# A change to a kernel

A Trainium2 kernel in raw Bass. Each change is traced through the code before it is run; then its result is given, and at the end why.

## The kernel

This version passes the check below. Parts that the changes do not touch are left out, as marked.

~~~python
from contextlib import ExitStack
import concourse.bass as bass
from concourse import mybir
ALU = mybir.AluOpType
ACT = mybir.ActivationFunctionType
F32 = mybir.dt.float32
BF16 = mybir.dt.bfloat16
F16 = mybir.dt.float16
U32 = mybir.dt.uint32
I32 = mybir.dt.int32
AX = mybir.AxisListType
P = 128
BIG = 1e30
EPS = 1e-5
def flamingo_block(nc, x_d, ctx_d, gx_d, gf_d, gate_d, exp_d, out_d):
    B, T, C = x_d.shape
    S = ctx_d.shape[1]
    E = gate_d.shape[0]
    CH = C // P
    NT = B * T // P
    GT = 4
    NG = NT // GT
    GW = GT * P
    GB = NG // B
    ORDER = [b * GB + g for g in (0, GB - 1, 1, GB - 2) for b in range(B)]
    SM = P
# ... lines 27 to 35 stand in the diff
    W1 = W + 1
    TW = W1 + 5
    WORD = TW // 2 - 1
# ... lines 39 to 46 stand in the diff
    NC = -(-NS // CS)
# ... lines 48 to 53 left out
    SR3 = 96
    K = 2
    TB = NT // B
    KT = K * TB
    JT = KT + E - 1
    assert B == 2 and T >= P
    NX = GT
    UX = 4
    UY = 8
    UP = 2
    AHEAD = 11
    SEQ = [(0, j) for j in range(AHEAD)]
# ... lines 66 to 70 left out
    IDS, PARTS = 1, 3
    SETS = IDS + PARTS + 1
    LAST = E + 1
    G = E + 1
    x2_d = [nc.dram_tensor(f"x2_rows{b}", (T, C), F32, kind="Internal").ap() for b in range(B)]
    dist_d = nc.dram_tensor("dist_rows", (ROWS, T), F32, kind="Internal").ap()
    stop_d = nc.dram_tensor("stops", (P, NS), F32, kind="Internal").ap()
    with ExitStack() as ctx:
        def sb(name, shape, dt=F32):
            return ctx.enter_context(nc.sbuf_tensor(name, shape, dt))
        def sem(name):
            return ctx.enter_context(nc.semaphore(name))
        psum = ctx.enter_context(nc.psum_tensor("psum", [P, 8, 512], F32))
        x = sb("tokens", [P, NT, C])
        big = sb("big", [P, CH, B * T])
# ... lines 86 to 94 stand in the diff
        half = NT * C // 2
# ... lines 96 to 117 left out
        columns = sb("columns", [P, W], BF16)
# ... lines 119 to 122 left out
        turnm, turnr = early[:, 0:HP], early[:, HP:2 * HP]
# ... lines 124 to 127 left out
        (cls, size, per, base, leave, inner, edge, outer, blk, sign, offs, offj, starts, inlane, jv, jcol) = (
            lv[:, k:k + 1] for k in range(16))
        last = sb("last_rows", [P, NB])
        flips = sb("flips", [P, P // 2])
        aab = sb("aab", [P, B])
# ... lines 133 to 136 left out
        cgx = sb("ctx_gate", [P, B, G])
# ... lines 138 to 144 stand in the diff
        side = sb("side", [P, B])
# ... lines 146 to 149 left out
        bigtile = prow[32:32 + PAD, :].bitcast(F32)[:, 0:T]
        ident = sb("ident", [P, P])
# ... lines 152 to 163 stand in the diff
        eps = sb("eps", [P, 1])
        gates = sb("gates", [P, 2])
# ... lines 166 to 179 stand in the diff
        stopr = work[:, 0:2, :].rearrange("p k c -> p (k c)")[:, 0:2 * (P + 160)].rearrange("p (k r) -> p k r", k=2)
        dsq, dst = work[:, 0:2, :], work[:, 2:4, :]
        gwT = sb("gwT", [P, CH, G])
        sc = sb("sc", [P, 4, NT])
        ssq, sd2 = bb, auxs
# ... lines 185 to 191 stand in the diff
            .rearrange("p (t e) -> p t e", e=E) for k in range(2))
        order = rf[:, NT * E + TB * G + 2 * TB * E:NT * E + TB * G + 3 * TB * E].rearrange("p (e t) -> p e t", e=E)
        tops = rf[:, NT * E + TB * G + 3 * TB * E:NT * E + TB * G + 3 * TB * E + 3 * TB].rearrange(
# ... lines 195 to 198 left out
        more = af[:, 2 * N:2 * N + E * TB]
# ... lines 200 to 215 left out
        sl = NT * E + TB * G + 3 * TB * E + 3 * TB
# ... lines 217 to 229 left out
        earlier = sb("earlier", [P, P], BF16)
        onesq = sb("onesq", [P, P], BF16)
        keep = aTf[:, C + JT * KT // 2:C + JT * KT // 2 + N]
        full = sb("full", [P, TB])
        tiles = sb("tiles", [P, JT])
# ... lines 235 to 256 left out
        s_x = [sem(f"x_in{g}") for g in range(NG)]
        s_ctx = sem("ctx_in")
        s_ctr = sem("ctx_rest_in")
        s_gates = sem("gates_in")
        s_pad = sem("pads_out")
        s_const = sem("consts")
        s_pc = sem("pool_chain")
        s_vc = sem("dve_chain")
# ... lines 265 to 285 stand in the diff
        s_do = [sem(f"dist_out{i}") for i in range(2)]
# ... lines 287 to 293 left out
        s_code = sem("codes_laid")
# ... lines 295 to 301 left out
        s_w = [sem(f"expert_in{i}") for i in range(2)]
# ... lines 303 to 306 left out
        s_gc = sem("gate_centred")
        s_gt2 = sem("gate_turned")
        s_gwc = sem("gateT_copied")
        s_cg = sem("ctx_gate_summed")
# ... lines 311 to 319 stand in the diff
        s_fill = sem("entries_filled")
# ... lines 321 to 363 left out
        exp_v = exp_d.rearrange("e (k p) c -> e p k c", p=P)
        def seg(b, h):
            return PAD + (2 * b + h) * SEG
        def skewed(b, h, s0, n):
            row = seg(b, h) - (NB - 1) + s0
            at = dist_d[row:row + n, (NB - 1) * W:NB * W]
            return bass.AP(at.tensor, at.offset, [[T - W, NB], [T, n], [1, W]])
        def tile_of(t):
            return x[:, bass.ds(t, 1), :].rearrange("p o c -> p (o c)")
        def column_of(a, t, j):
# ... lines 374 to 381 stand in the diff
        SQUARED = [[], [], [16, 17], [18, 19], [20, 21, 22], [23, 24, 25], [26, 27], [28, 29, 30], [31]]
# ... lines 383 to 386 left out
        def bank(t):
# ... lines 388 to 393 stand in the diff
            for k in range(2 * B + 1):
                sp.dma_start(dist_d[k * SEG:k * SEG + PAD, :], bigtile[:, :]).then_inc(s_pad, 16)
            def distances_out(u):
                b, h, g = UNITS[u]
                at = (GB - 1 - g if h else g) * GW
                sp.wait_ge(s_dd, u + 1)
# ... lines 400 to 406 stand in the diff
                    sp.wait_ge(s_row, (k - DR + 1) * CS)
                for h in range(2):
                    for b in range(B):
# ... lines 410 to 428 stand in the diff
                sp.dma_start(x[:, GT * g:GT * g + GT, :], x_v[g]).then_inc(s_x[g], 16)
            sp.wait_ge(s_stop, 2)
            sp.dma_start(stop_d[:, :], stops[:, :]).then_inc(s_so, 16)
            sp.wait_ge(s_so, 16)
            for h in range(2):
                for b in range(B):
                    q = (2 * h + b) * NB
                    at = stop_d[q:q + 1, 0 if h else NB - 1:NS]
# ... lines 437 to 454 left out
            for g in range(GB, NG):
                sp.wait_ge(s_x1, GT * (g + 1))
                sp.dma_start(out_v[g], x[:, GT * g:GT * g + GT, :]).then_inc(s_out[g], 16)
        @block.gpsimd
# ... lines 459 to 464 stand in the diff
            nc.gpsimd.memset(zeros[:, :], 0.0).then_inc(s_const, 1)
            nc.gpsimd.memset(onesq[:, :], 1.0).then_inc(s_pc, 1)
            nc.gpsimd.iota(lanei[:, 0:1], [[0, 1]], base=0, channel_multiplier=1).then_inc(s_const, 1)
# ... lines 468 to 484 left out
            for b in range(B):
                cols = flips[:, b * NB:(b + 1) * NB]
                nc.gpsimd.affine_select(out=cols, in_=cols, compare_op=ALU.not_equal, fill=1.0,
                                        base=1 - P // 2 - (b + 1) * NB, pattern=[[1, NB]],
                                        channel_multiplier=1).then_inc(s_const, 1)
            for q in range(2 * B):
                if q:
                    pool.wait_ge(s_pc, 6 + q)
                nc.gpsimd.affine_select(out=last[:, :], in_=last[:, :], compare_op=ALU.not_equal, fill=1.0,
                                        base=1 - (q + 1) * NB, pattern=[[1, NB]], channel_multiplier=1).then_inc(
# ... lines 495 to 509 stand in the diff
                           allow_small_or_imprecise_dtypes=True).then_inc(s_late, 1)
# ... lines 511 to 522 stand in the diff
                n += 1
                pool.wait_ge(s_ctxv, n)
                for p0, p1 in (((0, SR3),), ((32, 64), (64, SR3)), ((64, SR3),))[k]:
                    nc.gpsimd.tensor_copy(srs[p0:p1, :, 0:C], ar[p0:p1, :, :]).then_inc(s_ctxv, 1)
                    n += 1
                    pool.wait_ge(s_ctxv, n)
                if k < 2:
# ... lines 530 to 532 left out
                    nc.gpsimd.tensor_tensor(ar[p0:SR3, :, :], ar[p0:SR3, :, :], srs[p0:SR3, :, 0:C],
                                            ALU.subtract).then_inc(s_ctxv, 1)
                    n += 2
                    pool.wait_ge(s_ctxv, n)
# ... lines 537 to 542 stand in the diff
            nc.gpsimd.tensor_copy(itab[:, :, TW - 1], along(base)).then_inc(s_tabk, 1)
# ... lines 544 to 548 left out
            pool.wait_ge(s_cgc, 3)
            nc.gpsimd.iota(tilen[:, :, :], [[1, JT], [0, KT]], base=0, channel_multiplier=0,
                           allow_small_or_imprecise_dtypes=True).then_inc(s_late, 1)
            nc.gpsimd.iota(keep[:, :], [[0, E], [1, KT]], base=0, channel_multiplier=0,
# ... lines 553 to 559 stand in the diff
                n += 1
                pool.wait_ge(s_cgp, n)
                for p0, p1 in (((0, SR3),), ((32, 64), (64, SR3)), ((64, SR3),))[k]:
                    nc.gpsimd.tensor_copy(srs[p0:p1, :, C:C + G], cgr[p0:p1, :, :]).then_inc(s_cgp, 1)
# ... lines 564 to 621 left out
        def _(v):
            chain = [0]
            def link(ins):
                chain[0] += 1
                ins.then_inc(s_vc, 1)
# ... lines 627 to 633 stand in the diff
            for k in range(3):
# ... lines 635 to 646 left out
                link(v.memset(outer[q * NB:q * NB + 1, :], BIG))
# ... lines 648 to 691 stand in the diff
# ... lines 692 to 709 left out
# ... lines 710 to 717 stand in the diff
# ... lines 718 to 747 left out
            def spread(ap, dims):
                return bass.AP(ap.tensor, ap.offset, [ap.ap[0]] + dims)
# ... lines 750 to 808 left out
            link(v.tensor_scalar(y, owns, per, CODE, ALU.mult, ALU.subtract))
            v.tensor_scalar(ok, y, 0.0, None, ALU.is_gt)
            link(v.tensor_scalar(z, y, sign, offs, ALU.mult, ALU.add))
# ... lines 812 to 820 stand in the diff
            v.tensor_copy(stopr[hl, 1, H - 1:H], jcol[hl, :])
            v.tensor_copy(stopr[hi, 1, H + 1:S], stopr[hi, 0, H:S - 1])
            link(v.tensor_copy(stopr[hi, 1, H:H + 1], jcol[hi, :]))
            for k in range(2):
                ins = v.tensor_copy(stopr[:, k, 160:160 + SR3].rearrange("p (j r) -> p j r", j=3)[:, :, 0:SR],
# ... lines 826 to 834 left out
            def cells(b, half, between=lambda: None):
# ... lines 836 to 844 left out
# ... lines 845 to 851 stand in the diff
            def lnk(ins):
                ln[0] += 1
                ins.then_inc(s_gt, 1)
# ... lines 855 to 861 left out
            def scales(b):
                ts = slice(b * TB, (b + 1) * TB)
                v.wait_ge(s_sd2, b + 1)
                lnk(v.reciprocal(rs2[:, ts], sd2[:, ts]))
                v.tensor_tensor(sc[:, 0, ts], sc[:, 0, ts], rs2[:, ts], ALU.mult).then_inc(s_dif, 1)
# ... lines 867 to 873 stand in the diff
                lnk(v.tensor_tensor(logit[:, :, :], ug[:, :, 0:E], xgs[:, ts, :], ALU.add))
                v.scalar_tensor_tensor(nm2[:, ts], ug[:, :, E], -1.0, mv[:, ts, 0], ALU.mult,
                                       ALU.subtract).then_inc(s_m2, 1)
# ... lines 877 to 1023 left out
# ... lines 1024 to 1030 stand in the diff
                              ctx_d[:, SM:S, :].rearrange("b p c -> p b c")).then_inc(s_ctr, 16)
            act.dma_start(gates[:, 0:1], bass.AP(gx_d.tensor, gx_d.offset, [[0, P], [1, 1]])).then_inc(s_gates, 16)
            act.dma_start(gates[:, 1:2], bass.AP(gf_d.tensor, gf_d.offset, [[0, P], [1, 1]])).then_inc(s_gates, 16)
            def roots(i):
                g = ORDER[i]
                act.wait_ge(s_stat, GT * (i + 1))
                if i == 0:
                    act.wait_ge(s_eps, 1)
                nc.scalar.activation(std[:, GT * g:GT * g + GT], mv[:, GT * g:GT * g + GT, 1], ACT.Sqrt,
                                     bias=eps[:, 0:1]).then_inc(s_std, 1)
            def context_turned(n):
# ... lines 1042 to 1065 stand in the diff
                                     accum_out=gmean[:, :]).then_inc(s_gc, 1)
                act.wait_ge(s_gc, 1)
# ... lines 1068 to 1085 stand in the diff
                if h:
# ... lines 1087 to 1139 stand in the diff
                got = psum[0:G, 3, 0:B * S]
                nc.scalar.mul(cgT[:, :, 0:SM], got.rearrange("p (b r) -> p b r", b=B)[:, :, 0:SM],
                              tgates[0:G, 0:1]).then_inc(s_cgc, 1)
                for b in range(B):
                    rest = psum[0:G, 3, b * S + SM:b * S + SM + 1]
                    nc.scalar.mul(cgT[:, b, SM:SM + SR3].rearrange("p (k r) -> p k r", k=3)[:, :, 0:SR],
                                  bass.AP(rest.tensor, rest.offset, [rest.ap[0], [0, 3], [1, SR]]),
                                  tgates[0:G, 0:1]).then_inc(s_cgc, 1)
# ... lines 1148 to 1155 stand in the diff
            def table(c):
# ... lines 1157 to 1161 left out
            def keep_last(s):
# ... lines 1163 to 1165 left out
                    act.wait_ge(s_mm, 2 * (m - MR + 1))
# ... lines 1167 to 1173 stand in the diff
                table(c)
# ... lines 1175 to 1243 left out
            for n in range(NSEQ):
# ... lines 1245 to 1258 left out
                if n == len(SQUARED) - 1:
# ... lines 1260 to 1349 stand in the diff
                    pe.wait_ge(s_w[e % 2], 16 * (e // 2 + 1))
                if n >= 2:
                    pe.wait_ge(s_wc, n - 1)
                for k in range(GT):
                    ins = nc.tensor.transpose(psum[:, n % 2, k * P:(k + 1) * P],
# ... lines 1355 to 1368 left out
            def keep_last(s):
# ... lines 1370 to 1373 left out
                nc.tensor.matmul(psum[0:P // 2, 7, 0:W], flips[:, :], mrow[:, m % MR, :],
# ... lines 1375 to 1382 stand in the diff
                            rows = aT[:, b, c, 0:H] if h == 0 else aT[:, b, c, H:S][:, ::-1]
                            ins = nc.tensor.matmul(psum[0:G, 3, b * S + h * H:b * S + (h + 1) * H], gwT[:, c, :], rows,
                                                   start=(c == 0), stop=(c == CH - 1))
                ins.then_inc(s_cg, 1)
            def ctx_gate_turn():
                pe.wait_ge(s_cgc, 3)
                for b in range(B):
                    nc.tensor.transpose(psum[:, 3, 320 + b * G:320 + (b + 1) * G], cgT[:, b, 0:SM], ident[0:G, 0:G])
# ... lines 1391 to 1402 stand in the diff
                    keep_last(s)
# ... lines 1404 to 1408 left out
# ... lines 1409 to 1417 stand in the diff
                                ident[0:P // 2, 0:P // 2]).then_inc(s_bestp, 1)
# ... lines 1419 to 1421 left out
            for a, at in enumerate((0, 160)):
                for k in range(2):
                    lo = (2 * a + k) * B
                    ins = nc.tensor.matmul(psum[:, 4, lo:lo + B], stopr[:, k, at:at + P], side[:, :],
                                           start=True, stop=True)
            ins.then_inc(s_end, 1)
# ... lines 1428 to 1434 stand in the diff
                    pe.wait_ge(s_p, 2 * (t // (TB // 2) + 1))
# ... lines 1436 to 1438 left out
                to = (t % TB) * 3 * G
# ... lines 1440 to 1544 left out
_OUTS = [((2, 2048, 512), 'float32')]
# ... lines 1546 to 1561 left out
    got = tuple(r.results[0][f"out_{i}_dram"] for i in range(len(_OUTS)))
    return got[0]
~~~

## The check

Each version is built for the chip and then run in the instruction-level simulator with its race detector on. The run must end, and the outputs must be finite and agree with the reference within bounds. A version can fail by a data race, a semaphore race, a deadlock, NaN or inf, wrong values, a read of memory that it has not written, or a refusal by the build. The simulator fills memory that was never written with NaN and refuses most reads of bytes that still belong to an earlier tile.

## Change 1, to the kernel above

~~~diff
--- before.py
+++ after.py
@@ -27,9 +27,7 @@
     SR = S - SM
     H = S // 2
     assert S == 2 * H and GB == 4
-    UNITS = [(b, g // 2, g) for g in (0, 3, 1, 2) for b in range(B)]
-    UNITS += [(b, h, g) for h, g in ((0, 2), (1, 1)) for b in range(B)]
-    UNITS += [(b, h, g) for h, g in ((0, 3), (1, 0)) for b in range(B)]
+    UNITS = [(i % B, h, ORDER[i] % GB) for i in range(NG) for h in range(2)]
     NU = len(UNITS)
     NB = 32
     W = T // NB
@@ -39,8 +37,7 @@
     NS = H + NB - 1
     PAD = NB
     HP = 80
-    GP = 96
-    HG = GP + E
+    SG = S + E
     SEG = HP + PAD
     ROWS = 2 * B * SEG + PAD
     CS = 8
@@ -86,9 +83,6 @@
         xT = big
         expT = big[:, :, :].rearrange("p c n -> p (c n)").rearrange("p (e c d) -> p e c d", e=E, c=CH)
         prow = sb("prow", [P, 2 * B * T], BF16)
-        BK = 3 * B * GT
-        bbT = prow[0:BK, 0:NG // 2 * P].rearrange("p (j n) -> p j n", n=P)
-        pick = prow[0:BK, NG // 2 * P:NG // 2 * P + B * GT * HP].rearrange("p (k m) -> p k m", m=HP)
         pmain = prow[:, 0:B * T].rearrange("p (b t) -> p b t", b=B)
         prest = prow[:, B * T:2 * B * T].rearrange("p (b t) -> p b t", b=B)
         flat = x[:, :, :].rearrange("p t c -> p (t c)")
@@ -138,7 +132,6 @@
         cgr = sb("ctx_gate_rest", [SR3, B, G])
         gmean = sb("gate_means", [P, 1])[64:64 + E, :]
         stops = flat[:, half + (2 * NS + 1) * TW // 2:half + (2 * NS + 1) * TW // 2 + NS]
-        xg = prow[GP:HG, :].bitcast(F32)
         gw = prow[64:64 + E, :].bitcast(F32)[:, 0:C]
         cgT = flat[0:G, dlo + DR * CS * W1:dlo + DR * CS * W1 + B * (SM + SR3)].rearrange("p (b r) -> p b r", b=B)
         assert B * (SM + SR3) <= C and dlo + DR * CS * W1 + C <= half and (2 * NS + 1) * TW // 2 + NS <= half
@@ -152,12 +145,13 @@
         ones = sb("ones", [1, P])
         am = sb("am", [P, B, C])
         ar = sb("ar", [P, B, C])
-        SA = H + HG
-        aTf = sb("aT", [P, max(B * CH * SA, C + JT * KT // 2 + K * TB * E)])
-        aT = aTf[:, 0:B * CH * SA].rearrange("p (b c n) -> p b c n", b=B, c=CH)
+        aTf = sb("aT", [P, max(B * CH * SG, C + JT * KT // 2 + K * TB * E)])
+        aT = aTf[:, 0:B * CH * SG].rearrange("p (b c n) -> p b c n", b=B, c=CH)
         junk = aTf[:, 0:C]
-        aam = sb("aam", [P, B])
-        aar = sb("aar", [SR, B])
+        cst = sb("ctx_stats", [P, 2, B, 6])
+        cmv = sb("ctx_moments", [P, 2, B, 2])
+        aa = sb("ctx_norms", [P, 2, B])
+        aam, aar = aa[:, 0, :], aa[0:SR, 1, :]
         auxs = sb("aux", [P, NT])
         sm = sb("sm", [P, B, 3, C + G], BF16)
         srs = sb("srs", [SR3, B, C + G], BF16)
@@ -166,14 +160,15 @@
         tgates = sb("tgates", [P, 2])
         stagef = sb("stage", [P, 2 * GT * C])
         stage = stagef[:, :].rearrange("p (h k c) -> p h k c", h=2, k=GT)
+        ctxc = stage[:, 0, :, :]
+        sq = stagef[:, GT * C:GT * C + 2 * GT * SG].rearrange("p (r k n) -> p r k n", r=2, k=GT)
         x2 = stagef[:, :].rearrange("p (n c) -> p n c", c=C)
         st6 = sb("st6", [P, NT, 6])
         mv = sb("mv", [P, NT, 2])
         std = sb("std", [P, NT])
         rstd = sb("rstd", [P, NT])
         bb = sb("bb", [P, NT])
-        bb3 = sb("bb_pieces", [P, NG // 2, BK])
-        bbp = sb("bb_piece", [P, 3, B, GT], BF16)
+        xgs = sb("x_gate", [P, NT, E])
         work = sb("work", [P, 4, GW])
         tmpq = work[:, 2, 0:3 * NS].rearrange("p (k s) -> p k s", k=3)
         held = work[:, 2:4, :].rearrange("p k c -> p (k c)").bitcast(F16).rearrange("p (k c) -> p k c", k=2)
@@ -185,7 +180,6 @@
         rs2 = sb("rs2", [P, NT])
         nm2 = sb("nm2", [P, NT])
         af, rf = (a[:, :, :].rearrange("p b c -> p (b c)") for a in (am, ar))
-        xgs = rf[:, 0:NT * E].rearrange("p (t e) -> p t e", e=E)
         ug = rf[:, NT * E:NT * E + TB * G].rearrange("p (t e) -> p t e", e=G)
         logit, seen = (
             rf[:, NT * E + TB * G + k * TB * E:NT * E + TB * G + (k + 1) * TB * E]
@@ -265,21 +259,20 @@
         s_ac = sem("act_chain")
         s_zero = sem("rest_rows_zeroed")
         s_ctxv = sem("ctx_parts")
+        s_ident = sem("identity_set")
+        s_cc = sem("ctx_centred")
+        s_aam = sem("ctx_norms")
         s_aab = sem("ctx_norms_turned")
-        s_aTz = sem("ctxT_tail_zeroed")
         s_eps = sem("eps_set")
         s_edge = sem("wave_border_set")
         s_aTp = sem("ctx_transposed")
         s_aT = sem("ctxT_copied")
         s_stat = sem("stats")
         s_std = sem("std")
-        s_xn = sem("xn")
-        s_bb = sem("bb")
         s_tr = sem("tr")
         s_tra = sem("tr_copied")
-        s_bbp = sem("bb_rows")
-        s_bbr = sem("bb_rows_copied")
-        s_pick = sem("bb_pick_set")
+        s_d1 = sem("products_by_token")
+        s_ev = sem("squares_by_token")
         s_d2 = sem("d2")
         s_dq = sem("dq")
         s_dd = sem("dd")
@@ -311,9 +304,7 @@
         s_cgw = sem("ctx_gate_weights")
         s_cgc = sem("ctx_gate_copied")
         s_cgp = sem("ctx_gate_pieces")
-        s_xgr = sem("x_gate_rows")
-        s_xg = sem("x_gate_turned")
-        s_xgs = sem("x_gate_scaled")
+        s_xgs = sem("x_gate_kept")
         s_lfill = sem("lane_numbers_laid")
         s_word = sem("word")
         s_next = sem("neighbour_word")
@@ -374,8 +365,10 @@
             return a[:, bass.ds(t, 1), j:j + 1].rearrange("p o c -> p (o c)")
         left = [min(q + 1, NB - 1) for q in range(NB)]
         right = [max(q - 1, 0) for q in range(NB)]
-        CONSTS = 17
-        TR = (0, 1, 5, 6)
+        CONSTS = 16
+        AHEADS = 4
+        TR = (0, 1, 2, 3)
+        AT = (4, 5, 6, 7)
         CG_AT = 0
         RING = (4, 5, 0, 1, 2, 3)
         AR = len(RING)
@@ -388,6 +381,7 @@
             return RING[t % AR] if t < TB else LATE[t - TB]
         @block.sync
         def _(sp):
+            sp.dma_start(am[:, :, :], ctx_d[:, 0:SM, :].rearrange("b p c -> p b c")).then_inc(s_ctx, 16)
             for g in ORDER:
                 sp.dma_start(x[:, GT * g:GT * g + GT, :], x_v[g]).then_inc(s_x[g], 16)
             sp.wait_ge(s_const, CONSTS)
@@ -400,7 +394,7 @@
                 sp.dma_start(dist_d[seg(b, h):seg(b, h) + HP, at:at + GW], dst[0:HP, u % 2, :]).then_inc(s_do[u % 2], 16)
             def chunk(k):
                 n = min(CS, NS - k * CS)
-                units = min(NU, 4 * (k + 1))
+                units = NU // 2 if k == 0 else NU
                 for i in range(2):
                     sp.wait_ge(s_do[i], 16 * (units // 2))
                 if k >= DR:
@@ -410,19 +404,15 @@
                         q = (2 * h + b) * NB
                         sp.dma_start(dring[q:q + NB, k % DR, 0:n, 1:W1], skewed(b, h, k * CS, n)).then_inc(
                             s_dr[k % DR], 16)
-            for u in range(7):
+            for u in range(NU // 2):
                 distances_out(u)
             sp.wait_ge(s_pad, 16 * (2 * B + 1))
-            sp.wait_ge(s_xn, GT * 7)
+            sp.wait_ge(s_tr, CH * (NG - 1))
+            sp.wait_ge(s_stat, GT * (NG - 1))
             chunk(0)
-            distances_out(7)
-            chunk(1)
-            for u in range(8, 12):
+            for u in range(NU // 2, NU):
                 distances_out(u)
-            chunk(2)
-            for u in range(12, NU):
-                distances_out(u)
-            for k in range(3, NC):
+            for k in range(1, NC):
                 chunk(k)
             sp.wait_ge(s_fill, len(FILLS))
             for g in range(GB):
@@ -459,6 +449,9 @@
         def _(pool):
             nc.gpsimd.memset(ar[0:SR3, :, :], 0.0).then_inc(s_zero, 1)
             nc.gpsimd.memset(ident[:, :], 0.0).then_inc(s_pc, 1)
+            pool.wait_ge(s_pc, 1)
+            nc.gpsimd.affine_select(out=ident[:, :], in_=ident[:, :], compare_op=ALU.not_equal, fill=1.0, base=0,
+                                    pattern=[[-1, P]], channel_multiplier=1).then_inc(s_ident, 1)
             for a in (turnm, turnr, flips, last):
                 nc.gpsimd.memset(a[:, :], 0.0).then_inc(s_pc, 1)
             nc.gpsimd.memset(ones[:, :], 1.0).then_inc(s_const, 1)
@@ -495,15 +488,6 @@
                     s_pc if q < 2 * B - 1 else s_const, 1)
             nc.gpsimd.affine_select(out=earlier[:, :], in_=onesq[:, :], compare_op=ALU.is_gt, fill=0.0, base=0,
                                     pattern=[[1, P]], channel_multiplier=-1).then_inc(s_const, 1)
-            nc.gpsimd.affine_select(out=ident[:, :], in_=ident[:, :], compare_op=ALU.not_equal, fill=1.0, base=0,
-                                    pattern=[[-1, P]], channel_multiplier=1).then_inc(s_const, 1)
-            one = onesq[0:BK, 0:1]
-            nc.gpsimd.affine_select(out=pick, in_=bass.AP(one.tensor, one.offset, [one.ap[0], [0, B * GT], [0, HP]]),
-                                    compare_op=ALU.is_ge, fill=0.0, base=0, pattern=[[-3, B * GT], [0, HP]],
-                                    channel_multiplier=1).then_inc(s_pick, 1)
-            pool.wait_ge(s_pick, 1)
-            nc.gpsimd.affine_select(out=pick, in_=pick, compare_op=ALU.is_ge, fill=0.0, base=2,
-                                    pattern=[[3, B * GT], [0, HP]], channel_multiplier=-1).then_inc(s_pick, 1)
             nc.gpsimd.iota(ticks[:, :], [[1, HT]], base=0, channel_multiplier=0,
                            allow_small_or_imprecise_dtypes=True).then_inc(s_late, 1)
             nc.gpsimd.iota(numbers[:, :, :], [[0, K], [P, TB]], base=0, channel_multiplier=1,
@@ -511,12 +495,8 @@
             nc.gpsimd.iota(down[:, :], [[-1, E]], base=E, channel_multiplier=0,
                            allow_small_or_imprecise_dtypes=True).then_inc(s_late, 1)
             nc.gpsimd.memset(gwT[:, :, E], 1.0 / C).then_inc(s_late, 1)
-            pool.wait_ge(s_tr, CH * NG)
-            pool.wait_ge(s_xn, NT)
-            pool.wait_ge(s_ctx, 16)
-            pool.wait_ge(s_ctr, 48)
-            pool.wait_ge(s_ac, 2 * B)
-            pool.wait_ge(s_aT, 2 * B)
+            pool.wait_ge(s_cc, 2)
+            pool.wait_ge(s_aam, 1)
             n = 0
             for k in range(3):
                 nc.gpsimd.tensor_copy(sm[:, :, k, 0:C], am[:, :, :]).then_inc(s_ctxv, 1)
@@ -537,6 +517,8 @@
             def along(a):
                 return bass.AP(a.tensor, a.offset, [a.ap[0], [0, NS]])
             pool.wait_ge(s_lane, 1)
+            pool.wait_ge(s_tr, CH * NG)
+            pool.wait_ge(s_stat, NT)
             nc.gpsimd.memset(itab[:, :, 0], 0.0).then_inc(s_tabk, 1)
             nc.gpsimd.tensor_copy(itab[:, :, 1], along(leave)).then_inc(s_tabk, 1)
             nc.gpsimd.memset(itab[:, :, W + 2:TW - 1], 0.0).then_inc(s_tabk, 1)
@@ -553,7 +535,7 @@
                            allow_small_or_imprecise_dtypes=True).then_inc(s_late, 1)
             pool.wait_ge(s_late, 6)
             nc.gpsimd.tensor_scalar(keep[:, :], keep[:, :], 1.0, None, ALU.min).then_inc(s_late, 1)
-            pool.wait_ge(s_cgc, 5)
+            pool.wait_ge(s_cgc, 7)
             n = 0
             for k in range(3):
                 nc.gpsimd.tensor_copy(sm[:, :, k, C:C + G], cgx[:, :, :]).then_inc(s_cgp, 1)
@@ -627,7 +609,6 @@
                 v.wait_ge(s_vc, chain[0])
             v.memset(eps[:, :], EPS).then_inc(s_eps, 1)
             v.memset(bigtile[:, :], BIG).then_inc(s_const, 1)
-            v.memset(aT[:, :, :, S:SA], 0.0).then_inc(s_aTz, 1)
             link(v.memset(edge, BIG))
             for q in range(2 * B):
                 link(v.memset(edge[q * NB:q * NB + NB - 1, :], 0.0))
@@ -648,44 +629,69 @@
             for q in range(2 * B):
                 b = q % B
                 v.memset(side[q * NB:(q + 1) * NB, b:b + 1], 1.0)
-            def stats(i, ks):
+            def ctx_centred(r):
+                a = am if r == 0 else ar[0:SR3, :, :]
+                n = P if r == 0 else SR3
+                if r == 0:
+                    v.wait_ge(s_ctx, 16)
+                else:
+                    v.wait_ge(s_ctr, 48)
+                for b in range(B):
+                    ins = v.bn_stats(cst[0:n, r, b, :], a[:, b, :])
+                link(ins)
+                for b in range(B):
+                    ins = v.bn_aggr(cmv[0:n, r, b, :], cst[0:n, r, b, :])
+                link(ins)
+                for b in range(B):
+                    ins = v.tensor_scalar(ctxc[0:n, 2 * r + b, :], a[:, b, :], cmv[0:n, r, b, 0:1], None, ALU.subtract)
+                ins.then_inc(s_cc, 1)
+            def ctx_norms():
+                link(v.tensor_tensor(aa[:, :, :], cmv[:, :, :, 0], cmv[:, :, :, 0], ALU.mult))
+                link(v.tensor_tensor(aa[:, :, :], aa[:, :, :], cmv[:, :, :, 1], ALU.add))
+                v.tensor_scalar(aa[:, :, :], aa[:, :, :], float(C), None, ALU.mult).then_inc(s_aam, 1)
+            def stats(i):
                 g = ORDER[i]
+                sl = slice(GT * g, GT * g + GT)
                 v.wait_ge(s_x[g], 16)
-                for k in ks:
+                for k in range(GT):
                     ins = v.bn_stats(st6[:, GT * g + k, :], x[:, GT * g + k, :])
-                if ks[-1] == GT - 1:
-                    link(ins)
-                    for k in range(GT):
-                        v.bn_aggr(mv[:, GT * g + k, :], st6[:, GT * g + k, :]).then_inc(s_stat, 1)
-            def norm(i):
+                link(ins)
+                for k in range(GT):
+                    ins = v.bn_aggr(mv[:, GT * g + k, :], st6[:, GT * g + k, :])
+                    ins.then_inc(s_stat, 1)
+                v.wait_ge(s_stat, GT * (i + 1))
+                link(v.tensor_scalar(bb[:, sl], mv[:, sl, 1], EPS, None, ALU.add))
+                link(v.reciprocal(bb[:, sl], bb[:, sl]))
+                link(v.tensor_scalar(bb[:, sl], bb[:, sl], -float(C) * EPS, float(C), ALU.mult, ALU.add))
+            def squares_by_token(i):
                 g = ORDER[i]
                 sl = slice(GT * g, GT * g + GT)
                 v.wait_ge(s_std, i + 1)
                 link(v.reciprocal(rstd[:, sl], std[:, sl]))
                 if i >= 2:
-                    v.wait_ge(s_tr, CH * (i - 1))
+                    v.wait_ge(s_d2, 2 * (i - 1))
                 for k in range(GT):
                     t = GT * g + k
-                    v.tensor_scalar(stage[:, i % 2, k, :], x[:, t, :], mv[:, t, 0:1], rstd[:, t:t + 1],
-                                    ALU.subtract, ALU.mult).then_inc(s_xn, 1)
-            def by_batch(a):
-                return a.rearrange("p (b t) -> p b t", b=B)
-            def squared_norms(j):
-                ts = slice(GT * ORDER[2 * j], GT * ORDER[2 * j] + GT)
-                var = mv[:, :, :].rearrange("p (b t) k -> p b t k", b=B)[:, :, ts, 1]
-                rs, aux, bbs = by_batch(rstd[:, :])[:, :, ts], by_batch(auxs[:, :])[:, :, ts], by_batch(bb[:, :])[:, :, ts]
-                link(v.tensor_tensor(aux, var, rs, ALU.mult))
-                link(v.scalar_tensor_tensor(bbs, aux, float(C), rs, ALU.mult, ALU.mult))
-                for k in range(3):
-                    link(v.tensor_copy(bbp[:, k, :, :], bbs))
-                    if k < 2:
-                        link(v.tensor_tensor(bbs, bbs, bbp[:, k, :, :], ALU.subtract))
-                v.tensor_copy(bb3[:, j, :].rearrange("p (b t k) -> p k b t", k=3, b=B), bbp[:, :, :, :]).then_inc(s_bb, 1)
-            for i in range(NG):
-                stats(i, range(GT))
-                norm(i)
-                if i % 2:
-                    squared_norms(i // 2)
+                    got = psum[:, 4 + k // 2, k % 2 * SG:(k % 2 + 1) * SG]
+                    v.wait_ge(s_d1, GT * i + k + 1)
+                    v.tensor_scalar(sq[:, i % 2, k, :], got, rstd[:, t:t + 1], bb[:, t:t + 1],
+                                    ALU.mult, ALU.add).then_inc(s_ev, 1)
+                    if k % 2:
+                        v.tensor_copy(xgs[:, t - 1:t + 1, :],
+                                      psum[:, 4 + k // 2, 0:2 * SG].rearrange("p (k n) -> p k n", n=SG)[:, :, S:SG]).then_inc(
+                            s_xgs, 1)
+            v.memset(cmv[:, :, :, :], 0.0).then_inc(s_vc, 1)
+            chain[0] += 1
+            v.wait_ge(s_vc, chain[0])
+            ctx_centred(0)
+            ctx_centred(1)
+            ctx_norms()
+            for i in range(3):
+                stats(i)
+            for i in range(AHEADS):
+                squares_by_token(i)
+                if i + 3 < NG:
+                    stats(i + 3)
             v.wait_ge(s_const, CONSTS)
             v.tensor_copy(columns[:, :], counting[:, 1:W1])
             link(v.tensor_scalar(third[:, :], thirds[:, :], 0.0, None, ALU.is_ge))
@@ -710,8 +716,12 @@
             for k, f in enumerate((1.0, -0.5, -4.0 * W)):
                 ins = v.tensor_scalar(eye[:, k, :], ident[:, :], f, None, ALU.mult)
             ins.then_inc(s_lane, 1)
+            for i in range(AHEADS, NG):
+                squares_by_token(i)
+                if i + 3 < NG:
+                    stats(i + 3)
             dedge = flat[:, dlo:dlo + DR * CS * W1].rearrange("p (n w) -> p n w", w=W1)[:, :, 0]
-            v.wait_ge(s_xn, NT)
+            v.wait_ge(s_tr, CH * NG)
             link(v.memset(dedge, 0.0))
             link(v.tensor_scalar(dedge, dedge, edge, None, ALU.add))
             for s in range(NS):
@@ -812,9 +822,6 @@
             link(v.scalar_tensor_tensor(ok, y, float(W1), ok, ALU.is_le, ALU.mult))
             v.tensor_tensor(stops[0:P // 2, :], z[0:P // 2, :], ok[0:P // 2, :], ALU.mult).then_inc(s_stop, 1)
             v.tensor_tensor(stops[P // 2:P, :][:, ::-1], z[P // 2:P, :], ok[P // 2:P, :], ALU.mult).then_inc(s_stop, 1)
-            v.wait_ge(s_xg, 1)
-            v.tensor_tensor(xgs[:, :, :], psum[:, 2, 0:NT * E].rearrange("p (t e) -> p t e", e=E),
-                            spread(std[:, 0:1], [[1, NT], [0, E]]), ALU.mult).then_inc(s_xgs, 1)
             hi = slice(P // 2, P)
             v.wait_ge(s_si, 16 * 2 * B)
             v.tensor_copy(stopr[hl, 1, 0:H - 1], stopr[hl, 0, 1:H])
@@ -845,7 +852,7 @@
                 for k, rows in enumerate((pmain, prest)):
                     v.wait_ge(s_held, n + k + 1)
                     v.tensor_tensor(rows[:, b, cols], held[:, k, :], ticks[:, :], ALU.is_equal).then_inc(s_p, 1)
-            v.wait_ge(s_ac, 2 * B + 1)
+            v.wait_ge(s_ac, 1)
             cells(0, 0)
             cells(0, 1)
             ln = [0]
@@ -867,7 +874,7 @@
             def choose(b, between=lambda: None):
                 ts = slice(b * TB, (b + 1) * TB)
                 v.wait_ge(s_u, TB * (b + 1))
-                v.wait_ge(s_xgs, 1)
+                v.wait_ge(s_xgs, 2 * NG)
                 v.tensor_reduce(ug[:, :, :], psum[:, 6, 0:TB * 3 * G].rearrange("p (t j e) -> p t e j", j=3, e=G),
                                 AX.X, ALU.add).then_inc(s_ur, 1)
                 v.wait_ge(s_ur, b + 1)
@@ -1024,7 +1031,6 @@
         @block.scalar
         def _(act):
             act.dma_start(gw[:, :], gate_d).then_inc(s_gin, 16)
-            act.dma_start(am[:, :, :], ctx_d[:, 0:SM, :].rearrange("b p c -> p b c")).then_inc(s_ctx, 16)
             act.wait_ge(s_zero, 1)
             for k in range(3):
                 act.dma_start(ar[32 * k:32 * k + SR, :, :],
@@ -1042,24 +1048,14 @@
                 b, r = n % B, n // B
                 act.wait_ge(s_aTp, n + 1)
                 lo, cnt = (0, SM) if r == 0 else (SM, SR)
-                got = psum[:, 2 + n % 2, 0:CH * cnt].rearrange("p (c i) -> p c i", c=CH)
+                got = psum[:, AT[n], 0:CH * cnt].rearrange("p (c i) -> p c i", c=CH)
                 if r == 0:
                     nc.scalar.mul(aT[:, b, :, 0:H], got[:, :, 0:H], -2.0)
                 nc.scalar.mul(aT[:, b, :, S + H - lo - cnt:S + H - max(lo, H)][:, :, ::-1],
                               got[:, :, max(lo, H) - lo:cnt], -2.0).then_inc(s_aT, 1)
-            def context_norms():
-                for a, aa, n in ((am, aam, SM), (ar, aar, SR)):
-                    if n == SM:
-                        act.wait_ge(s_ctx, 16)
-                    else:
-                        act.wait_ge(s_ctr, 48)
-                    for b in range(B):
-                        nc.scalar.activation(dst[0:n, 0, :], a[0:n, b, :], ACT.Square,
-                                             accum_out=aa[0:n, b:b + 1]).then_inc(s_ac, 1)
-                        act.wait_ge(s_ac, (b + 1) + (B if n == SR else 0))
             def context_norms_turned():
                 act.wait_ge(s_aab, 1)
-                nc.scalar.copy(aab[0:HP, :], psum[0:HP, 7, 0:B]).then_inc(s_aab, 1)
+                nc.scalar.copy(aab[0:HP, :], psum[0:HP, 7, P:P + B]).then_inc(s_aab, 1)
             def gate_centred():
                 act.wait_ge(s_gin, 16)
                 nc.scalar.activation(dst[64:64 + E, 1, :], gw[:, :], ACT.Copy, scale=-1.0 / C,
@@ -1068,18 +1064,14 @@
                 nc.scalar.activation(gw[:, :], gw[:, :], ACT.Identity, bias=gmean[:, 0:1]).then_inc(s_gc, 1)
             def gate_turned():
                 act.wait_ge(s_gt2, 1)
-                act.wait_ge(s_aTz, 1)
-                got = psum[:, 7, 64:64 + CH * E].rearrange("p (c e) -> p c e", c=CH)
+                got = psum[:, 6, P:P + CH * E].rearrange("p (c e) -> p c e", c=CH)
                 for b in range(B):
-                    nc.scalar.copy(aT[:, b, :, H + GP:H + HG], got).then_inc(s_gwc, 1)
+                    nc.scalar.copy(aT[:, b, :, S:SG], got).then_inc(s_gwc, 1)
                 nc.scalar.copy(gwT[:, :, 0:E], got).then_inc(s_gwc, 1)
             def copy(i, c):
                 g = ORDER[i]
                 act.wait_ge(s_tr, CH * i + c + 1)
                 nc.scalar.copy(xT[:, c, g * GW:(g + 1) * GW], psum[:, TR[c], :]).then_inc(s_tra, 1)
-            def bb_row(j):
-                act.wait_ge(s_bbp, j + 1)
-                nc.scalar.copy(bbT[:, j, :], psum[0:BK, 4, 0:P]).then_inc(s_bbr, 1)
             def distances(u):
                 b, h, g = UNITS[u]
                 act.wait_ge(s_d2, u + 1)
@@ -1087,53 +1079,48 @@
                     act.wait_ge(s_aab, 2)
                 if u >= 2:
                     act.wait_ge(s_dd, u - 1)
-                nc.scalar.activation(dsq[0:HP, u % 2, :], psum[0:HP, 2 + u % 2, :], ACT.Relu,
+                nc.scalar.activation(dsq[0:HP, u % 2, :], psum[0:HP, 6 + u % 2, :], ACT.Relu,
                                      bias=(aab if h else aam)[0:HP, b:b + 1]).then_inc(s_dq, 1)
                 act.wait_ge(s_dq, u + 1)
                 if u >= 2:
                     act.wait_ge(s_do[u % 2], 16 * (u // 2))
                 to = dst[0:HP, u % 2, :]
                 nc.scalar.activation(to[:, ::-1] if h else to, dsq[0:HP, u % 2, :], ACT.Sqrt).then_inc(s_dd, 1)
-                if h:
-                    at = (b * GB + g) * GW
-                    nc.scalar.copy(xg[:, at:at + GW], psum[GP:HG, 2 + u % 2, :]).then_inc(s_xgr, 1)
+            gate_centred()
             roots(0)
             for n in range(B):
                 context_turned(n)
-            for i in range(NG):
+            for c in range(CH):
+                copy(0, c)
+            for n in range(B, 2 * B):
+                context_turned(n)
+            gate_turned()
+            context_norms_turned()
+            roots(1)
+            for i in range(1, NG):
                 for c in range(CH):
                     copy(i, c)
-                if i == 0:
-                    for n in range(B, 2 * B):
-                        context_turned(n)
                 if i + 1 < NG:
                     roots(i + 1)
-                else:
-                    for e in range(2):
-                        act.dma_start(stage[:, e, :, :], exp_v[e]).then_inc(s_w[e], 16)
-                if i == 0:
-                    context_norms()
-                    gate_centred()
-                if i % 2:
-                    bb_row(i // 2)
-                if i >= 1:
-                    distances(i - 1)
-                if i == 1:
-                    context_norms_turned()
-                if i == 2:
-                    gate_turned()
+                if i >= 2:
+                    for h in range(2):
+                        distances(2 * (i - 2) + h)
+            act.dma_start(stage[:, 0, :, :], exp_v[0]).then_inc(s_w[0], 16)
             def codes_laid(k):
                 if k == 0:
-                    act.wait_ge(s_xn, NT)
+                    act.wait_ge(s_stat, NT)
                     act.wait_ge(s_lane, 1)
                 n0, n1 = k * (NS + 1) // 4, (k + 1) * (NS + 1) // 4
                 nc.scalar.copy(words[:, n0:n1, 0:W1 + 1], bass.AP(codes[:, :].tensor, codes[:, :].offset,
                                                                   [codes[:, :].ap[0], [0, n1 - n0], [1, W1 + 1]])).then_inc(
                     s_code, 1)
-            for u in range(NG - 1, NU):
+            for u in range(NU - 4, NU):
                 distances(u)
-                if u >= NG + 1 and u < NG + 5:
-                    codes_laid(u - NG - 1)
+                if u % 2 == 0:
+                    codes_laid((u - NU + 4) // 2)
+            act.dma_start(stage[:, 1, :, :], exp_v[1]).then_inc(s_w[1], 16)
+            for k in (2, 3):
+                codes_laid(k)
             def ctx_gate():
                 act.wait_ge(s_cg, 1)
                 act.wait_ge(s_cgw, 1)
@@ -1148,8 +1135,10 @@
             def ctx_gate_rows():
                 act.wait_ge(s_cg, 2)
                 for to, n, at in ((cgx, P, 320), (cgr, SR3, 352)):
-                    nc.scalar.mul(to[:, :, :].rearrange("p b e -> p (b e)"), psum[0:n, 3, at:at + B * G],
+                    nc.scalar.mul(to[:, :, 0:E], psum[0:n, 3, at:at + B * G].rearrange("p (b e) -> p b e", e=G)[:, :, 0:E],
                                   -0.5).then_inc(s_cgc, 1)
+                for r, (to, n) in enumerate(((cgx, P), (cgr, SR3))):
+                    nc.scalar.mul(to[:, :, E], cmv[0:n, r, :, 0], tgates[0:n, 0:1]).then_inc(s_cgc, 1)
             def expert_in(n):
                 act.wait_ge(s_wt, n + 1)
                 nc.scalar.copy(expT[:, n // CH, n % CH, :], psum[:, n % 2, :]).then_inc(s_wc, 1)
@@ -1167,7 +1156,7 @@
                 nc.scalar.mul(mrow[:, m % MR, :], rring[:, s % RR, 1:W1], last[:, m:m + 1]).then_inc(s_mk, 1)
             act.wait_ge(s_gates, 32)
             nc.scalar.activation(tgates[:, :], gates[:, :], ACT.Tanh).then_inc(s_ac, 1)
-            act.wait_ge(s_ac, 2 * B + 1)
+            act.wait_ge(s_ac, 1)
             for c in range(NC):
                 for s in range(max(H - 1, c * CS), min(NS, (c + 1) * CS)):
                     keep_last(s)
@@ -1260,90 +1249,75 @@
                     shares(1)
         @block.tensor
         def _(pe):
-            pe.wait_ge(s_const, CONSTS)
-            pe.wait_ge(s_ctx, 16)
             def context(n):
                 b, r = n % B, n // B
-                if n == B:
-                    pe.wait_ge(s_ctr, 48)
-                a, cnt = (am, SM) if r == 0 else (ar, SR)
-                if n >= 2:
-                    pe.wait_ge(s_aT, n - 1)
+                pe.wait_ge(s_cc, r + 1)
+                cnt = SM if r == 0 else SR
                 for c in range(CH):
-                    ins = nc.tensor.transpose(psum[:, 2 + n % 2, c * cnt:(c + 1) * cnt], a[0:cnt, b, c * P:(c + 1) * P],
+                    ins = nc.tensor.transpose(psum[:, AT[n], c * cnt:(c + 1) * cnt], ctxc[0:cnt, n, c * P:(c + 1) * P],
                                               ident[0:cnt, 0:cnt])
                 ins.then_inc(s_aTp, 1)
             def context_norms():
-                pe.wait_ge(s_ac, 2 * B)
-                nc.tensor.matmul(psum[0:HP, 7, 0:B], turnm[:, :], aam[:, :], start=True, stop=False)
-                nc.tensor.matmul(psum[0:HP, 7, 0:B], turnr[0:SR, :], aar[:, :], start=False, stop=True).then_inc(s_aab, 1)
+                pe.wait_ge(s_const, CONSTS)
+                pe.wait_ge(s_aam, 1)
+                nc.tensor.matmul(psum[0:HP, 7, P:P + B], turnm[:, :], aam, start=True, stop=False)
+                nc.tensor.matmul(psum[0:HP, 7, P:P + B], turnr[0:SR, :], aar, start=False, stop=True).then_inc(s_aab, 1)
             def gate():
                 pe.wait_ge(s_gc, 2)
-                pe.wait_ge(s_aab, 2)
                 for k in range(CH):
-                    ins = nc.tensor.transpose(psum[:, 7, 64 + k * E:64 + (k + 1) * E], gw[:, k * P:(k + 1) * P],
+                    ins = nc.tensor.transpose(psum[:, 6, P + k * E:P + (k + 1) * E], gw[:, k * P:(k + 1) * P],
                                               ident[64:64 + E, 64:64 + E])
                 ins.then_inc(s_gt2, 1)
             def transposes(i):
-                pe.wait_ge(s_xn, GT * (i + 1))
+                g = ORDER[i]
+                pe.wait_ge(s_x[g], 16)
                 for c in range(CH):
                     if i:
                         pe.wait_ge(s_tra, CH * (i - 1) + c + 1)
                     for k in range(GT):
                         ins = nc.tensor.transpose(psum[:, TR[c], k * P:(k + 1) * P],
-                                                  stage[:, i % 2, k, c * P:(c + 1) * P], ident[:, :])
+                                                  x[:, GT * g + k, c * P:(c + 1) * P], ident[:, :])
                     ins.then_inc(s_tr, 1)
-            def bb_turn(j):
-                pe.wait_ge(s_bb, j + 1)
-                if j:
-                    pe.wait_ge(s_bbr, j)
-                nc.tensor.transpose(psum[0:BK, 4, 0:P], bb3[:, j, :], ident[:, :]).then_inc(s_bbp, 1)
-            def products(u, turn=None):
-                b, h, g = UNITS[u]
-                j = ORDER.index(b * GB + g) // 2
-                at = (b * GB + g) * GW
-                if u >= 2:
-                    pe.wait_ge(s_dq, u - 1)
-                    was = sum(h for _, h, _ in UNITS[:u - 1])
-                    if was:
-                        pe.wait_ge(s_xgr, was)
-                m = HG if h else HP
-                if h:
-                    pe.wait_ge(s_gwc, B)
-                to = psum[:, 2 + u % 2, :]
-                for c in range(CH):
-                    ins = nc.tensor.matmul(to[0:m, :], aT[:, b, c, h * H:h * H + m], xT[:, c, at:at + GW],
-                                           start=(c == 0), stop=(c == CH - 1))
-                    if c == 0 and turn is not None:
-                        bb_turn(turn)
-                    if c == CH - 2:
-                        if turn is not None or u == 0:
-                            pe.wait_ge(s_bbr, j + 1)
-                        if u == 0:
-                            pe.wait_ge(s_pick, 2)
-                        for k in range(GT):
-                            nc.tensor.matmul(to[0:HP, k * P:(k + 1) * P], pick[:, b * GT + k, :], bbT[:, j, :],
-                                             start=False, stop=False)
-                ins.then_inc(s_d2, 1)
+            def products(i):
+                b, at = ORDER[i] // GB, ORDER[i] * GW
+                pe.wait_ge(s_tra, CH * (i + 1))
+                for k in range(GT):
+                    if i and k % 2 == 0:
+                        pe.wait_ge(s_ev, GT * (i - 1) + k + 2)
+                        pe.wait_ge(s_xgs, 2 * (i - 1) + k // 2 + 1)
+                    to = psum[:, 4 + k // 2, k % 2 * SG:(k % 2 + 1) * SG]
+                    for c in range(CH):
+                        ins = nc.tensor.matmul(to, xT[:, c, at + k * P:at + (k + 1) * P], aT[:, b, c, :],
+                                               start=(c == 0), stop=(c == CH - 1))
+                    ins.then_inc(s_d1, 1)
+            def turned_back(i):
+                pe.wait_ge(s_ev, GT * (i + 1))
+                for h in range(2):
+                    if i:
+                        pe.wait_ge(s_dq, 2 * (i - 1) + h + 1)
+                    for k in range(GT):
+                        ins = nc.tensor.transpose(psum[0:HP, 6 + h, k * P:(k + 1) * P], sq[:, i % 2, k, h * H:h * H + HP],
+                                                  ident[:, :])
+                    ins.then_inc(s_d2, 1)
+            pe.wait_ge(s_ident, 1)
             for n in range(B):
                 context(n)
             transposes(0)
             for n in range(B, 2 * B):
                 context(n)
+            gate()
+            context_norms()
+            transposes(1)
             pe.wait_ge(s_aT, 2 * B)
-            pe.wait_ge(s_aTz, 1)
-            for i in range(1, NG + 1):
-                if i < NG:
-                    transposes(i)
-                else:
-                    pe.wait_ge(s_tra, CH * NG)
-                products(i - 1, i // 2 if i % 2 else None)
-                if i == 1:
-                    context_norms()
-                if i == 2:
-                    gate()
-            for u in range(NG, NU):
-                products(u)
+            pe.wait_ge(s_gwc, B + 1)
+            pe.wait_ge(s_aab, 2)
+            for i in range(NG):
+                products(i)
+                if i:
+                    turned_back(i - 1)
+                if i + 2 < NG:
+                    transposes(i + 2)
+            turned_back(NG - 1)
             def expert_turn(n):
                 e, c = n // CH, n % CH
                 if c == 0:
@@ -1375,8 +1349,6 @@
                                  start=(m == 0), stop=(m == NB - 1)).then_inc(s_mm, 1)
             def ctx_gate():
                 pe.wait_ge(s_late, 4)
-                pe.wait_ge(s_gwc, B + 1)
-                pe.wait_ge(s_dq, NU)
                 for b in range(B):
                     for h in range(2):
                         for c in range(CH):
@@ -1391,12 +1363,8 @@
                     ins = nc.tensor.transpose(psum[0:SR3, 3, 352 + b * G:352 + (b + 1) * G], cgT[:, b, SM:SM + SR3],
                                               ident[0:G, 0:G])
                 ins.then_inc(s_cg, 1)
-            def x_gate(t):
-                ins = nc.tensor.transpose(psum[:, 2, t * E:(t + 1) * E], xg[:, t * P:(t + 1) * P],
-                                          ident[GP:HG, GP:HG])
-                if t == NT - 1:
-                    ins.then_inc(s_xg, 1)
-            pe.wait_ge(s_tra, CH * NG)
+            pe.wait_ge(s_dq, NU)
+            pe.wait_ge(s_xgs, 2 * NG)
             pe.wait_ge(s_lane, 1)
             for c in range(NC):
                 for s in range(max(H - 1, c * CS), min(NS, (c + 1) * CS)):
@@ -1409,9 +1377,6 @@
                 if c < E:
                     for n in range(CH):
                         expert_turn(CH * c + n)
-                else:
-                    for t in range(6 * (c - E), min(6 * (c - E) + 6, NT)):
-                        x_gate(t)
             pe.wait_ge(s_best, 1)
             nc.tensor.transpose(psum[0:1, 4, P:P + 2 * NB], best[0:P // 2, 0:1], ident[0:P // 2, 0:P // 2])
             nc.tensor.transpose(psum[0:1, 4, P + 2 * NB:P + 4 * NB], best[0:P // 2, 1:2],
@@ -1428,7 +1393,6 @@
             pe.wait_ge(s_ctxv, 11)
             pe.wait_ge(s_cgp, 11)
             pe.wait_ge(s_wc, CH * E)
-            pe.wait_ge(s_xgs, 1)
             def gated(t):
                 b = t // TB
                 if t % (TB // 2) == 0:
~~~

### Trace

1. Hunks in order.
- `UNITS` is now 16 units ordered `(i, h)`; `SG = S + E` replaces `GP`, `HG`.
- `bbT`, `pick`, `xg` go. `aT` has width `SG`. New are `cst`, `cmv`, `aa` (`aam`, `aar` are its views), `ctxc = stage[:, 0]`, `sq` (in stage half 1) and a separate `xgs`.
- Semaphores `s_ident`, `s_cc`, `s_aam`, `s_d1`, `s_ev` are added; `s_xn`, `s_bb`, `s_pick`, `s_xg`, `s_aTz` and others are removed.
- `CONSTS = 16`, `TR` banks 0-3, `AT` banks 4-7.
- Sync: loads `am`; the chunk schedule and its waits change.
- Pool: `ident` is built earlier; the context pieces wait on `s_cc`, `s_aam`; `s_cgc` waits for 7.
- Vector: `ctx_centred`, `ctx_norms`, new `stats`, `squares_by_token` (banks 4, 5).
- Scalar: banks 4-7, reordered calls, expert loads into `stage` moved, `s_ac` waits for 1.
- Tensor: transposes straight from `x`, `products` into banks 4/5, `turned_back` into banks 6/7.

2. Sizes. NT = 32, NG = 8, GB = 4, CH = 4, GW = 512, ORDER = [0,4,3,7,1,5,2,6], NU = 16. S and E are not printed. `sq` starts at element 2048 of `stagef` and needs 8·SG ≤ 2048; two SG-wide products per bank need the same SG ≤ 256. With H ≤ HP = 80, S is at most 160, which leaves room.

3. Counts. `CONSTS` drops by one, as the `ident` select leaves `s_const`; the `ident` memset still increments `s_pc` once, so `6 + q` holds. `s_ac` loses the 2·B norm increments, so tanh gives 1. `s_cgc`: 3 + 2 + 2 = 7. `s_xgs`: 2 per group, 16 in all. `s_d2`, `s_dq`, `s_dd` reach 16. All agree.

4. First reads. `cmv` is memset and waited for before `ctx_norms` reads all 128 partitions. `ctxc[0:cnt, n]` with n = 2r + b matches the writer `ctxc[0:n, 2*r+b]`. `ar[0:96]` is zeroed before the three loads (`act.wait_ge(s_zero, 1)`), and Vector waits `s_ctr` 48. `aT` columns `S:SG` are now written by `gate_turned`, so no tail is left unwritten. `sq[..., H:H+80]` lies inside S + E when H + 80 ≤ 2H + E, which depends on the unprinted S.

5. Banks 4-7 at the start. Tensor: `context(0)` bank 4, `context(1)` bank 5, `transposes(0)`, `context(2)` bank 6 columns 0:4·SR, `context(3)` bank 7, then `gate()` writing `psum[:, 6, P + k*E:...]`, then `context_norms()` writing `psum[0:HP, 7, P:P+B]`.
Scalar reads bank 6 in `context_turned(2)` after `act.wait_ge(s_aTp, 3)`, and bank 7 in `context_turned(3)` after `s_aTp` 4.
Does `gate()` wait for that read? Its only wait is `pe.wait_ge(s_gc, 2)`; `pe.wait_ge(s_aab, 2)` was removed. `s_gc` reaches 2 in `gate_centred()`, now the first Scalar call, long before `context_turned(2)`. The wait `pe.wait_ge(s_aT, 2 * B)` stands only after `transposes(1)`. So the gate transposes into bank 6, all partitions, are unordered with Scalar's read of bank 6, all partitions. The columns are disjoint if 4·SR ≤ 128, but the Trainium skill, "PSUM — Partial Sum Buffer", states that two engines on the same bank and quadrant collide even on disjoint columns. This is an unordered bank conflict.

6. Bank 7 likewise. `context_norms()` on Tensor waits on `s_const` 16 and `s_aam` 1, from Pool and Vector. Neither depends on Scalar's `context_turned(3)`, whose completion is `s_aT` 4. The matmul writes partitions 0-79 of bank 7 while Scalar may read it. A second conflict of the same kind.

7. Is there an indirect order? `context(2)` needs `s_cc` 2 (Vector, from DMA). Scalar reaches `context_turned(2)` after `roots(0)` and `copy(0, 0..3)`; Tensor does not wait on `s_tra` until `transposes(1)`, after `gate()`. No Scalar increment later than `s_gc` reaches Tensor before `gate()`. A schedule can let `gate()` finish first, since Scalar is delayed by `roots(0)`, yet `context_turned(2)` waits only on `s_aTp` 3, incremented before the gate transposes, so no semaphore orders the pair in either direction.

8. Steady loop, banks 4/5. `products(0)` follows `s_aT` 4, `s_gwc` 3, `s_aab` 2, closing the early reads. Inside a group: Vector reads bank 4, columns 0:SG, after `s_d1 ≥ 4i+1`, while Tensor goes on to k = 1 and writes bank 4, columns SG:2SG, with no wait (`if i and k % 2 == 0`). For i = 0: `s_d1` = 1 releases the `tensor_scalar`, and the k = 1 matmuls run alongside. The same happens for k = 2, 3 in bank 5, in every group. A third bank conflict, and one that overlaps in time on nearly any schedule. Across groups: i = 1, k = 0 waits `s_ev` 2 and `s_xgs` 1; k = 2 waits `s_ev` 4 and `s_xgs` 2; i = 7, k = 2 waits `s_ev` 28, `s_xgs` 14. Those close.

9. Banks 6/7 and `sq`. `turned_back(i)` waits `s_ev` 4(i+1) and `s_dq` 2(i−1)+h+1, the Relu of the previous user. `squares_by_token(i)` waits `s_d2` 2(i−1), freeing slot i % 2. For i = 2 that is 2, the end of `turned_back(0)`. Closed.

10. Deadlock check. `roots(1)` is called before the loop; the loop starts at i = 1 with `roots(2)`, so `s_std` counts 8 in order. Scalar at i: copies need `transposes(i)`, issued after `products(i−2)` and `turned_back(i−3)`. `roots(i+1)` needs `stats(i+1)`, issued after `squares_by_token(i−2)`, needing `products(i−2)`, already past. `distances(2(i−2)+h)` needs `turned_back(i−2)`, after `products(i−1)`, whose `s_tra` 4i and `s_ev` from group i−2 are met. No cycle in the printed lines; the Vector block between groups 3 and 4 is partly left out.

11. Expert loads. `stage[:, 0]` is reloaded after Scalar has waited `s_aTp` 4, which covers Tensor's reads of `ctxc`. `stage[:, 1]` is loaded after `distances(15)` waited `s_d2` 16, covering `sq`. Both close.

12. Pool on `am`, `ar`. Pool modifies them after `s_cc` 2, which follows Vector's reads. `aam` for `distances(0)` has no own wait, but `s_d2` comes after Tensor's wait on `s_aam`.

13. `chunk(0)` writes `dring`, aliasing `x`, after `s_tr` 28 and `s_stat` 28; which tiles it covers is left out. It needs only groups g = 0 (forward) and 3 (reversed) plus neighbours; `units = 8` covers i = 0..3. The arithmetic of the centred product was not found wrong and comes later than the races.

14. Weighing. Steps 5, 6 and 8 show Tensor writes and Scalar or Vector reads on one PSUM bank and quadrant with no semaphore between them. The first met is `gate()` against `context_turned(2)` on bank 6; the k = 0 read against the k = 1 write on bank 4 repeats in all eight groups. The byte ranges are disjoint, so a pass would need a detector that ignores banks. The forecast is a data race in the form of a PSUM bank conflict.

Verdict before the run: it fails with a data race (chance of passing: 14 in 100).

### Result

The version failed with a data race.

~~~text
PsumBankConflict: PSUM bank conflict (core 0): PE WRITE(psum) and the earlier PE WRITE(psum) both use PSUM bank 6, partitions 0-31, and nothing orders them: the earlier instruction is PE instruction #28 and engine PE is only synchronized with PE instructions through #0. PSUM collision: two Tensor Engine matmuls from different row tiles (stationary operands at SBUF partitions 0 and 64, tiling mode 32x128) write the same PSUM bank quadrant (partitions 0-127 and 0-127) without ordering. The PE array runs different row tiles of one tiling mode concurrently; on trn2 this is NRT error 1004 (PSUM_COLLISION) at 4 or more fp32 columns per matmul and silently wrong sums at 1-2 columns.
Prior Instruction I-4361 :  PE Matmult out=[dt.float32@psum_set+3150:[[4096, 128], [1, 26]]] in=[dt.float32@ident_set:[[128, 26], [1, 26]], dt.float32@stage_set+1408:[[4096, 26], [1, 128]]] start_tensor_calc=True stop_tensor_calc=True is_transpose=True tile_size=(32, 128) tile_position=(0, 0)  update:S[ctx_transposed]++1
Current Instruction I-4368 :  PE Matmult wait:S[gate_centred]>=2 out=[dt.float32@psum_set+3200:[[4096, 128], [1, 8]]] in=[dt.float32@ident_set+8256:[[128, 8], [1, 8]], dt.float32@prow_set+262144:[[4096, 8], [1, 128]]] start_tensor_calc=True stop_tensor_calc=True is_transpose=True tile_size=(32, 128) tile_position=(64, 0) 
~~~

## Trying a fix

The message names two Tensor writes, not step 5's Scalar read. The earlier, I-4361, is the last transpose of `context(2)`: 26 rows from partition 0, bank 6, offset 3150 = 6·512 + 78. The current, I-4368, is the first of `gate()`: 8 rows from partition 64, offset 3200 = 6·512 + 128. Its only wait, `s_gc` 2, does not follow `context(2)`. Dropping `pe.wait_ge(s_aab, 2)` and moving both `context(2)` and the gate to bank 6, with `gate()` now ahead of `pe.wait_ge(s_aT, 2 * B)`, set this off. A repair needs a wait that follows both that write and Scalar's read: `s_aT` 4 before `gate()` also covers bank 7 in `context_norms()` (step 6). Step 8's slip is mended in Vector: both products of a bank must be complete before its first read.

~~~diff
--- before.py
+++ after.py
@@ -674,5 +674,5 @@
                     t = GT * g + k
                     got = psum[:, 4 + k // 2, k % 2 * SG:(k % 2 + 1) * SG]
-                    v.wait_ge(s_d1, GT * i + k + 1)
+                    v.wait_ge(s_d1, GT * i + k // 2 * 2 + 2)
                     v.tensor_scalar(sq[:, i % 2, k, :], got, rstd[:, t:t + 1], bb[:, t:t + 1],
                                     ALU.mult, ALU.add).then_inc(s_ev, 1)
@@ -1306,8 +1306,8 @@
             for n in range(B, 2 * B):
                 context(n)
+            pe.wait_ge(s_aT, 2 * B)
             gate()
             context_norms()
             transposes(1)
-            pe.wait_ge(s_aT, 2 * B)
             pe.wait_ge(s_gwc, B + 1)
             pe.wait_ge(s_aab, 2)
~~~

`s_aT` reaches 4 only after Scalar has waited for `s_aTp` 4, so the gate and norm writes follow both context transposes and their reads. Scalar needs nothing from `gate()` before that point, so no cycle arises. Vector now waits for `s_d1` 2 or 4 of each group; Tensor issues the odd product without a further wait. A race or wrong value in left-out lines could still have been hidden behind the first fault, but a pass is likely. Chance of passing: 77 in 100.

The patched version passed the check.

The run confirms that the named fault is gone; the patched version was not run on a chip. The patch cures it: `s_aT` 4 orders `gate()` and `context_norms()` behind the context transposes and their reads. It gives up `gate()` overlapping those reads, and Vector's even read overlapping the odd product. The `s_d1` hunk was not tested alone, so the run does not show that the check needs it; the bank rule quoted in step 5 does call for it. The `s_aT` wait could also stand inside `gate()`.

## Why change 1 failed

The deciding rule comes from the message and the Trainium skill, "PSUM — Partial Sum Buffer": writes from different row tiles of one tiling mode into one bank and quadrant must be synchronised; queue order is not enough. Before the change, `gate()` wrote bank 7 and the contexts used banks 2 and 3, so the two never shared a bank.

On a chip (not run), four `context(3)` transposes separate the named pair, so its overlap is unsettled, but the same missing wait exposes Scalar's read of bank 6 to a collision.

The trace in hindsight. The forecast was right, with the right bank and missing wait but the wrong partner. Step 5 decided it by showing that `gate()` waits only on `s_gc` 2, yet it never compared the row tiles of the two Tensor writes.

Step 14 is false in "The first met is `gate()` against `context_turned(2)`": the first reported is `gate()` against the write of `context(2)`.

The faults of steps 5, 6 and 8 are absent from the patched version. The message settles steps 2, 4 and 5: SR = 26, E = 8, S = 154, SG = 162, H + 80 = 157 ≤ 162, 4·SR = 104 ≤ 128. Steps 10 and 13 rested partly on left-out lines. Step 13 is false in "plus neighbours": by `skewed`, the 8 steps of `chunk(0)` reach distance rows only in columns 0-511, which hold g = 0 forward and g = 3 reversed, and read pad rows elsewhere.

To carry over. When a change moves Tensor outputs into a shared PSUM bank, compare the start partitions of their operands. Writes from different row tiles of one tiling mode into one bank and quadrant need a semaphore wait that follows the earlier write's completion, or an explicit drain between them, even on disjoint columns.
